# Hand-scheduled attention and mixture-of-experts block: five engine streams with explicit semaphores over four batches

A Trainium2 kernel in raw Bass, reviewed for correctness before it was run.

## The reference

~~~python
import numpy as np
import jax
import jax.numpy as jnp
def _softmax(x, axis=-1):
    return jax.nn.softmax(x, axis=axis)
def _gelu(x):
    return jax.nn.gelu(x, approximate=True)
def _silu(x):
    return jax.nn.silu(x)
def _sigmoid(x):
    return jax.nn.sigmoid(x)
def _layernorm(x, axis=-1, eps=1e-05):
    m = jnp.mean(x, axis=axis, keepdims=True)
    v = jnp.var(x, axis=axis, keepdims=True)
    return (x - m) / jnp.sqrt(v + eps)
def _scatter_add(tgt, idx, src, axis=0):
    return tgt.at[idx].add(src)
def _segment_sum(src, seg, n):
    return jax.ops.segment_sum(src, seg, n)
kernel_name = 'mk_sandwich_d1_jaxref_r8_fa8151'
def setup_inputs(seed: int=0):
    np.random.seed(seed)
    _w = jnp.asarray
    def _L0_attn_setup():
        import jax, jax.numpy as jnp
        import numpy as np
        B, S, D_IN, D_H = (4, 256, 128, 128)
        key = jax.random.key(seed)
        ks = jax.random.split(key, 7)
        s_in = 1.0 / np.sqrt(D_IN)
        x = jax.random.normal(ks[0], (B, S, D_IN), dtype=jnp.float32)
        Wq = jax.random.uniform(ks[1], (D_IN, D_H), jnp.float32, -s_in, s_in)
        Wk = jax.random.uniform(ks[2], (D_IN, D_H), jnp.float32, -s_in, s_in)
        Wv = jax.random.uniform(ks[3], (D_IN, D_H), jnp.float32, -s_in, s_in)
        bq = jax.random.uniform(ks[4], (D_H,), jnp.float32, -s_in, s_in)
        bk = jax.random.uniform(ks[5], (D_H,), jnp.float32, -s_in, s_in)
        bv = jax.random.uniform(ks[6], (D_H,), jnp.float32, -s_in, s_in)
        return {'x': x, 'Wq': Wq, 'bq': bq, 'Wk': Wk, 'bk': bk, 'Wv': Wv, 'bv': bv}
    _L0_attn_in = _L0_attn_setup()
    def _L0_ffn_setup():
        import jax, jax.numpy as jnp
        import numpy as np
        B, S, D, H, M, E, K = (8, 256, 128, 256, 64, 8, 2)
        EH = H // 2
        def _layernorm(x, g, b, eps=1e-05):
            mu = jnp.mean(x, axis=-1, keepdims=True)
            var = jnp.var(x, axis=-1, keepdims=True)
            return (x - mu) * jax.lax.rsqrt(var + eps) * g + b
        key = jax.random.key(seed)
        ks = jax.random.split(key, 16)
        sc = lambda *shape: 1.0 / np.sqrt(shape[0])
        return {'inputs_embeds': jax.random.normal(ks[0], (B, S, D), jnp.float32), 'W_enc': jax.random.normal(ks[1], (D, H), jnp.float32) * sc(D), 'b_enc': jnp.zeros((H,), jnp.float32), 'W_s2c': jax.random.normal(ks[2], (H, M), jnp.float32) * sc(H), 'b_s2c': jnp.zeros((M,), jnp.float32), 'Wr': jax.random.normal(ks[3], (M, E), jnp.float32) * sc(M), 'br': jnp.zeros((E,), jnp.float32), 'W1': jax.random.normal(ks[4], (E, M, EH), jnp.float32) * sc(M), 'b1': jnp.zeros((E, EH), jnp.float32), 'W2': jax.random.normal(ks[5], (E, EH, M), jnp.float32) * sc(EH), 'b2': jnp.zeros((E, M), jnp.float32), 'W_c2s': jax.random.normal(ks[6], (M, H), jnp.float32) * sc(M), 'b_c2s': jnp.zeros((H,), jnp.float32), 'W_dec': jax.random.normal(ks[7], (H, D), jnp.float32) * sc(H), 'b_dec': jnp.zeros((D,), jnp.float32), 'ln_g': jnp.ones((D,), jnp.float32), 'ln_b': jnp.zeros((D,), jnp.float32)}
    _L0_ffn_in = _L0_ffn_setup()
    _d = {'L0_attn_x': _L0_attn_in['x'], 'L0_attn_Wq': _L0_attn_in['Wq'], 'L0_attn_bq': _L0_attn_in['bq'], 'L0_attn_Wk': _L0_attn_in['Wk'], 'L0_attn_bk': _L0_attn_in['bk'], 'L0_attn_Wv': _L0_attn_in['Wv'], 'L0_attn_bv': _L0_attn_in['bv'], 'L0_ffn_W_enc': _L0_ffn_in['W_enc'], 'L0_ffn_b_enc': _L0_ffn_in['b_enc'], 'L0_ffn_W_s2c': _L0_ffn_in['W_s2c'], 'L0_ffn_b_s2c': _L0_ffn_in['b_s2c'], 'L0_ffn_Wr': _L0_ffn_in['Wr'], 'L0_ffn_br': _L0_ffn_in['br'], 'L0_ffn_W1': _L0_ffn_in['W1'], 'L0_ffn_b1': _L0_ffn_in['b1'], 'L0_ffn_W2': _L0_ffn_in['W2'], 'L0_ffn_b2': _L0_ffn_in['b2'], 'L0_ffn_W_c2s': _L0_ffn_in['W_c2s'], 'L0_ffn_b_c2s': _L0_ffn_in['b_c2s'], 'L0_ffn_W_dec': _L0_ffn_in['W_dec'], 'L0_ffn_b_dec': _L0_ffn_in['b_dec'], 'L0_ffn_ln_g': _L0_ffn_in['ln_g'], 'L0_ffn_ln_b': _L0_ffn_in['ln_b']}
    _x0 = _d['L0_attn_x']
    _d['L0_attn_x'] = jax.random.normal(jax.random.fold_in(jax.random.key(seed), 1), (4, 512, 128), dtype=_x0.dtype)
    del _x0
    return _d
def reference(L0_attn_x, L0_attn_Wq, L0_attn_bq, L0_attn_Wk, L0_attn_bk, L0_attn_Wv, L0_attn_bv, L0_ffn_W_enc, L0_ffn_b_enc, L0_ffn_W_s2c, L0_ffn_b_s2c, L0_ffn_Wr, L0_ffn_br, L0_ffn_W1, L0_ffn_b1, L0_ffn_W2, L0_ffn_b2, L0_ffn_W_c2s, L0_ffn_b_c2s, L0_ffn_W_dec, L0_ffn_b_dec, L0_ffn_ln_g, L0_ffn_ln_b):
    def _L0_attn_ref(x, Wq, bq, Wk, bk, Wv, bv):
        import jax, jax.numpy as jnp
        import numpy as np
        B, S, D_IN, D_H = (4, 256, 128, 128)
        q = jnp.einsum('bsd,dh->bsh', x, Wq) + bq
        k = jnp.einsum('bsd,dh->bsh', x, Wk) + bk
        v = jnp.einsum('bsd,dh->bsh', x, Wv) + bv
        scale = jnp.asarray(D_H, x.dtype) ** 0.5
        scores = jnp.einsum('bqh,bkh->bqk', q, k) / scale
        probs = jax.nn.softmax(scores, axis=-1)
        return jnp.einsum('bqk,bkh->bqh', probs, v)
    def _L0_ffn_ref(inputs_embeds, W_enc, b_enc, W_s2c, b_s2c, Wr, br, W1, b1, W2, b2, W_c2s, b_c2s, W_dec, b_dec, ln_g, ln_b):
        import jax, jax.numpy as jnp
        import numpy as np
        B, S, D, H, M, E, K = (8, 256, 128, 256, 64, 8, 2)
        EH = H // 2
        def _layernorm(x, g, b, eps=1e-05):
            mu = jnp.mean(x, axis=-1, keepdims=True)
            var = jnp.var(x, axis=-1, keepdims=True)
            return (x - mu) * jax.lax.rsqrt(var + eps) * g + b
        b, s, d = inputs_embeds.shape
        spikes_enc = jax.nn.sigmoid(inputs_embeds @ W_enc + b_enc)
        flat = spikes_enc.reshape(b * s, -1)
        cont = flat @ W_s2c + b_s2c
        probs = jax.nn.softmax(cont @ Wr + br, axis=-1)
        topk_w, topk_idx = jax.lax.top_k(probs, K)
        topk_w = topk_w / jnp.sum(topk_w, axis=-1, keepdims=True)
        gate = jnp.sum(jax.nn.one_hot(topk_idx, E, dtype=cont.dtype) * topk_w[..., None], axis=1)
        h = jax.nn.relu(jnp.einsum('tm,emh->eth', cont, W1) + b1[:, None, :])
        y = jnp.einsum('eth,ehm->etm', h, W2) + b2[:, None, :]
        expert_out = jnp.einsum('etm,te->tm', y, gate)
        spikes_moe = jax.nn.sigmoid(expert_out @ W_c2s + b_c2s)
        spikes_moe = spikes_moe.reshape(b, s, -1)
        decoded = spikes_moe @ W_dec + b_dec
        return _layernorm(decoded, ln_g, ln_b)
    x = L0_attn_x
    x = x + _layernorm(_L0_attn_ref(_layernorm(x, axis=-1), L0_attn_Wq, L0_attn_bq, L0_attn_Wk, L0_attn_bk, L0_attn_Wv, L0_attn_bv), axis=-1)
    x = x + _layernorm(_L0_ffn_ref(_layernorm(x, axis=-1), L0_ffn_W_enc, L0_ffn_b_enc, L0_ffn_W_s2c, L0_ffn_b_s2c, L0_ffn_Wr, L0_ffn_br, L0_ffn_W1, L0_ffn_b1, L0_ffn_W2, L0_ffn_b2, L0_ffn_W_c2s, L0_ffn_b_c2s, L0_ffn_W_dec, L0_ffn_b_dec, L0_ffn_ln_g, L0_ffn_ln_b), axis=-1)
    return x
_drawn_inputs = setup_inputs
def setup_inputs(seed=0):
    import zlib
    import numpy as np
    out = dict(_drawn_inputs(seed))
    spreads = {'L0_ffn_b_enc': (0.0, 0.8),
     'L0_ffn_b_s2c': (0.0, 0.1),
     'L0_ffn_br': (0.0, 0.1),
     'L0_ffn_b1': (0.0, 0.63),
     'L0_ffn_b2': (0.0, 0.498),
     'L0_ffn_b_c2s': (0.0, 0.274),
     'L0_ffn_b_dec': (0.0, 0.1),
     'L0_ffn_ln_g': (1.0, 0.2),
     'L0_ffn_ln_b': (0.0, 0.1)}
    factors = {'L0_attn_bq': 3.444, 'L0_attn_bk': 64.0}
    for name, (base, spread) in spreads.items():
        noise = np.random.default_rng([zlib.crc32(name.encode()), seed]).standard_normal(out[name].shape)
        drawn = base * np.exp(spread * noise) if base else spread * noise
        out[name] = jnp.asarray(drawn.astype(out[name].dtype))
    for name, factor in factors.items():
        out[name] = (out[name] * factor).astype(out[name].dtype)
    return out
~~~

## The kernel

A first version; none has passed the check yet.

The kernel computes the whole block for four batches of 512 tokens, with one instruction stream per engine and semaphores placed by hand. Attention for batch b+1 and projections for batch b+2 are interleaved with the feed-forward part of batch b, so that the tensor engine has other work while results are evacuated. The eight PSUM banks are split into fixed attention banks and a ring of three for the feed-forward products. Softmax normalisation is folded into the layernorm's epsilon, sigmoid is computed through tanh, and the expert `W1` and c2s weights use high/low float32r splits to keep precision.

~~~python
from contextlib import ExitStack
import concourse.bass as bass
from concourse import mybir
ALU = mybir.AluOpType
ACT = mybir.ActivationFunctionType
AX_X = mybir.AxisListType.X
F32 = mybir.dt.float32
F32R = mybir.dt.float32r
BF16 = mybir.dt.bfloat16
U32 = mybir.dt.uint32
P = 128
EPS = 1e-5
def attention_moe_block(
    nc: bass.Bass,
    x, Wq, bq, Wk, bk, Wv, bv,
    W_enc, b_enc, W_s2c, b_s2c, Wr, br, W1, b1, W2, b2,
    W_c2s, b_c2s, W_dec, b_dec, ln_g, ln_b,
    out,
):
    B, S, D = x.shape
    H = W_enc.shape[1]
    M = W_s2c.shape[1]
    E = Wr.shape[1]
    EH = W1.shape[2]
    T = S // P
    HC = H // P
    assert D == P and EH == P and M == 64 and E == 8 and T * D == 512 and E * M == 512
    SCALE = float(D) ** -0.5
    R_Q, R_K, R_ENC, R_C2S, R_B1 = 0, 1, 2, 2 + HC, 2 + 2 * HC
    R_S2C = R_B1 + E
    ROWS = R_S2C + 1
    x_dram = x.rearrange("b (p t) d -> b p t d", t=T)
    out_dram = out.rearrange("b (p t) d -> b p t d", t=T)
    with ExitStack() as ctx:
        def sb(name, shape, dt=F32):
            return ctx.enter_context(nc.sbuf_tensor(name, shape, dt))
        def psum(name):
            return ctx.enter_context(nc.psum_tensor(name, [P, 512], F32))
        def sem(name):
            return ctx.enter_context(nc.semaphore(name))
        ident = sb("ident", [P, P])
        ones = sb("ones", [P, P])
        ones_bf = sb("ones_bf", [P, P], BF16)
        expert_no = sb("expert_no", [P, E])
        minus_half = sb("minus_half", [P, T])
        wq = sb("wq", [P, D])
        wk = sb("wk", [P, D])
        wv = sb("wv", [P, D])
        bv_all = sb("bv_all", [P, D])
        bias_rows = sb("bias_rows", [ROWS, P])
        bias_cols = sb("bias_cols", [P, ROWS])
        bias_half = sb("bias_half", [P, 2 * HC])
        bq_scaled = sb("bq_scaled", [P, 1])
        w_enc = sb("w_enc", [P, H])
        w_s2c_raw = sb("w_s2c_raw", [P, HC, M])
        w_s2c = sb("w_s2c", [P, HC, 2, M])
        b_cont = sb("b_cont", [P, 1])
        w_r = sb("w_r", [M, E])
        br_all = sb("br_all", [P, E])
        w1_raw = sb("w1_raw", [P, E, EH])
        w1_hi = sb("w1_hi", [P, E, EH], F32R)
        w1_lo = sb("w1_lo", [P, E, EH], F32R)
        w2 = sb("w2", [P, E, M])
        b2_row = sb("b2_row", [P, E * M])
        b2_rest = sb("b2_rest", [P, E * M])
        b2_hi = sb("b2_hi", [P, E * M], BF16)
        b2_mid = sb("b2_mid", [P, E * M], BF16)
        b2_stack = sb("b2_stack", [P, E * M], BF16)
        w_c2s_raw = sb("w_c2s_raw", [P, H])
        w_c2s_hi = sb("w_c2s_hi", [P, H], F32R)
        w_c2s_lo = sb("w_c2s_lo", [P, H], F32R)
        w_dec_raw = sb("w_dec_raw", [P, HC, D])
        w_dec = sb("w_dec", [P, HC, D])
        b_dec_row = sb("b_dec_row", [1, D])
        b_dec_sum = sb("b_dec_sum", [P, D])
        b_dec_rest = sb("b_dec_rest", [P, D])
        b_dec_hi = sb("b_dec_hi", [P, D], BF16)
        b_dec_mid = sb("b_dec_mid", [P, D], BF16)
        b_dec_stack = sb("b_dec_stack", [P, D], BF16)
        g_all = sb("g_all", [P, D])
        b_all = sb("b_all", [P, D])
        x_in = sb("x_in", [P, B, T, D])
        x_mid = sb("x_mid", [P, B, T, D])
        x_out = sb("x_out", [P, B, T, D])
        xn = sb("xn", [P, 2, T, D])
        xnT = sb("xnT", [P, 2, S])
        qT = sb("qT", [P, 2, S])
        kT = sb("kT", [P, 2, S])
        v = sb("v", [P, 2, T, D])
        neg_max = sb("neg_max", [P, 2, T])
        prob_sum = sb("prob_sum", [P, 2, T])
        probs = sb("probs", [P, 2, T, S])
        probsT = sb("probsT", [P, 2, T, T, P])
        attn = sb("attn", [P, 2, T, D])
        hn = sb("hn", [P, 2, T, D])
        hT = sb("hT", [P, 2, S])
        spikes = sb("spikes", [P, 2, HC, S])
        cont = sb("cont", [P, 2, S])
        cont_parts = sb("cont_parts", [P, 2, S], F32R)
        logits = sb("logits", [P, 2, T, E])
        top = sb("top", [P, 2, T, 8])
        top_no = sb("top_no", [P, 2, T, 8], U32)
        top_diff = sb("top_diff", [P, 2, T])
        e2 = sb("e2", [P, 2, T])
        e_sum = sb("e_sum", [P, 2, T])
        w_first = sb("w_first", [P, 2, T])
        w_second = sb("w_second", [P, 2, T])
        pick1 = sb("pick1", [P, 2, T, E])
        pick2 = sb("pick2", [P, 2, T, E])
        gate = sb("gate", [P, 2, T, E])
        hidden = sb("hidden", [P, E, S])
        gated = sb("gated", [P, 2, E, M])
        moe = sb("moe", [P, 2, T, 2, M])
        moe_parts = sb("moe_parts", [P, 2, S], F32R)
        spikes2 = sb("spikes2", [P, 2, HC, S])
        z1 = sb("z1", [P, 2, T, D])
        z = sb("z", [P, 2, T, D])
        zn = sb("zn", [P, 2, T, D])
        LN_X, LN_ATT, LN_MID, LN_DEC, LN_Z = range(5)
        stats = sb("stats", [P, 5, 2, T, 6])
        mean_var = sb("mean_var", [P, 5, 2, T, 2])
        eps_term = sb("eps_term", [P, 2, T])
        var_eps = sb("var_eps", [P, 5, 2, T])
        rstd = sb("rstd", [P, 5, 2, T])
        ps_s = [psum("ps_s0"), psum("ps_s1")]
        ps_t = psum("ps_t")
        ps_a = psum("ps_a")
        ps_o = psum("ps_o")
        ring = [psum("ps_f0"), psum("ps_f1"), psum("ps_f2")]
        F_HT, F_ENC, F_CONT, F_LOGIT, F_H = 0, 1, 1 + HC, 2 + HC, 3 + HC
        F_Y = F_H + E
        F_MT = F_Y + T
        F_C2S = F_MT + 1
        F_DEC = F_C2S + HC
        assert (F_DEC + 1) % 3 == 0
        def slot(product):
            return ring[product % 3]
        d_x = [sem(f"d_x{b}") for b in range(B)]
        d_qkv = sem("d_qkv")
        d_rows = sem("d_rows")
        d_enc = sem("d_enc")
        d_s2c = sem("d_s2c")
        d_router = sem("d_router")
        d_w1 = sem("d_w1")
        d_w2 = sem("d_w2")
        d_b2 = sem("d_b2")
        d_c2s = sem("d_c2s")
        d_dec = sem("d_dec")
        d_ln = sem("d_ln")
        d_out = sem("d_out")
        g_zero = sem("g_zero")
        g_const = sem("g_const")
        g_s2c = sem("g_s2c")
        g_dec = sem("g_dec")
        g_zero_rows = sem("g_zero_rows")
        g_eps = [sem(f"g_eps{n}") for n in range(5)]
        g_rstd = [sem(f"g_rstd{n}") for n in range(5)]
        pe_bias = sem("pe_bias")
        pe_bcont = sem("pe_bcont")
        pe_bdec = sem("pe_bdec")
        pe_xnT = sem("pe_xnT")
        pe_q = sem("pe_q")
        pe_k = sem("pe_k")
        pe_v = sem("pe_v")
        pe_s = sem("pe_s")
        pe_pT = sem("pe_pT")
        pe_o = sem("pe_o")
        pe_hT = sem("pe_hT")
        pe_enc = sem("pe_enc")
        pe_cont = sem("pe_cont")
        pe_logit = sem("pe_logit")
        pe_h = sem("pe_h")
        pe_y = sem("pe_y")
        pe_moeT = sem("pe_moeT")
        pe_c2s = sem("pe_c2s")
        pe_dec = sem("pe_dec")
        a_xnT = sem("a_xnT")
        a_q = sem("a_q")
        a_k = sem("a_k")
        a_exp = sem("a_exp")
        a_pT = sem("a_pT")
        a_hT = sem("a_hT")
        a_enc = sem("a_enc")
        a_cont = sem("a_cont")
        a_e2 = sem("a_e2")
        a_h = sem("a_h")
        a_c2s = sem("a_c2s")
        v_bias = sem("v_bias")
        v_bias2 = sem("v_bias2")
        v_bcont = sem("v_bcont")
        v_w1 = sem("v_w1")
        v_c2s = sem("v_c2s")
        v_b2 = sem("v_b2")
        v_bdec = sem("v_bdec")
        v_stats = [sem(f"v_stats{n}") for n in range(5)]
        v_mv = [sem(f"v_mv{n}") for n in range(5)]
        v_xn = sem("v_xn")
        v_v = sem("v_v")
        v_max = sem("v_max")
        v_epst = sem("v_epst")
        v_attn = sem("v_attn")
        v_mid = sem("v_mid")
        v_hn = sem("v_hn")
        v_hi = sem("v_hi")
        v_cont = sem("v_cont")
        v_logit = sem("v_logit")
        v_top = sem("v_top")
        v_topno = sem("v_topno")
        v_diff = sem("v_diff")
        v_gate = sem("v_gate")
        v_gated = sem("v_gated")
        v_moe = sem("v_moe")
        v_mhi = sem("v_mhi")
        v_mparts = sem("v_mparts")
        v_z1 = sem("v_z1")
        v_z = sem("v_z")
        v_zn = sem("v_zn")
        v_out = sem("v_out")
        block = ctx.enter_context(nc.Block())
        @block.sync
        def _(sp):
            for b in range(B):
                sp.dma_start(x_in[:, b], x_dram[b]).then_inc(d_x[b], 16)
                if b == 0:
                    sp.dma_start(wk[:, :], Wk).then_inc(d_qkv, 16)
                    sp.dma_start(wv[:, :], Wv).then_inc(d_qkv, 16)
            sp.dma_start(w_s2c_raw[:, :, :], W_s2c.rearrange("(c p) m -> p c m", p=P)).then_inc(d_s2c, 16)
            for half in range(2):
                sp.dma_start(w1_raw[half * M:(half + 1) * M], W1.rearrange("e m h -> m e h")).then_inc(d_w1, 16)
            sp.dma_start(w2[:, :, :], W2.rearrange("e h m -> h e m")).then_inc(d_w2, 16)
            sp.dma_start(w_dec_raw[:, :, :], W_dec.rearrange("(c p) d -> p c d", p=P)).then_inc(d_dec, 16)
            sp.dma_start(b_dec_row[:, :], b_dec.rearrange("(a d) -> a d", a=1)).then_inc(d_dec, 16)
            for half in range(2):
                sp.dma_start(w_c2s_raw[half * M:(half + 1) * M], W_c2s).then_inc(d_c2s, 16)
            for b in range(B):
                sp.wait_ge(v_out, b + 1)
                sp.dma_start(out_dram[b], x_out[:, b]).then_inc(d_out, 16)
            sp.wait_ge(d_out, 16 * B)
        @block.gpsimd
        def _(pool):
            nc.gpsimd.memset(ident[:, :], 0.0).then_inc(g_zero, 1)
            nc.gpsimd.memset(minus_half[:, :], -0.5).then_inc(g_const, 1)
            pool.wait_ge(g_zero, 1)
            nc.gpsimd.affine_select(out=ident[:, :], in_=ident[:, :], compare_op=ALU.not_equal, fill=1.0, base=0,
                                    pattern=[[-1, P]], channel_multiplier=1).then_inc(g_const, 1)
            def inverse_std(n, b):
                pool.wait_ge(v_mv[n], T * (b + 1))
                variance = mean_var[:, n, b % 2, :, 1]
                if n == LN_ATT:
                    pool.wait_ge(v_epst, b + 1)
                    nc.gpsimd.tensor_tensor(var_eps[:, n, b % 2], variance, eps_term[:, b % 2], ALU.add).then_inc(
                        g_eps[n], 1)
                else:
                    nc.gpsimd.tensor_scalar(var_eps[:, n, b % 2], variance, EPS, None, ALU.add).then_inc(g_eps[n], 1)
                pool.wait_ge(g_eps[n], b + 1)
                nc.gpsimd.tensor_tensor(rstd[:, n, b % 2], var_eps[:, n, b % 2], minus_half[:, :], ALU.pow).then_inc(
                    g_rstd[n], 1)
            nc.gpsimd.memset(b_dec_stack[:, :], 0.0).then_inc(g_zero_rows, 1)
            nc.gpsimd.memset(b2_stack[:, :], 0.0).then_inc(g_zero_rows, 1)
            nc.gpsimd.memset(b2_row[:, :], 0.0).then_inc(g_zero_rows, 1)
            pool.wait_ge(g_zero_rows, 3)
            for row in (0, 32, 64):
                pool.dma_start(b2_row[row:row + 1, :], b2.rearrange("(a e) m -> a (e m)", a=1)).then_inc(d_b2, 16)
            inverse_std(LN_X, 0)
            nc.gpsimd.memset(ones[:, :], 1.0).then_inc(g_const, 1)
            nc.gpsimd.memset(ones_bf[:, :], 1.0).then_inc(g_const, 1)
            for e in range(E):
                nc.gpsimd.memset(expert_no[:, e:e + 1], float(e)).then_inc(g_const, 1)
            pool.wait_ge(d_s2c, 16)
            for half in range(2):
                nc.gpsimd.tensor_scalar(w_s2c[:, :, half], w_s2c_raw[:, :, :], 0.5, None, ALU.mult).then_inc(g_s2c, 1)
            inverse_std(LN_X, 1)
            pool.wait_ge(d_dec, 32)
            nc.gpsimd.tensor_scalar(w_dec[:, :, :], w_dec_raw[:, :, :], 0.5, None, ALU.mult).then_inc(g_dec, 1)
            inverse_std(LN_ATT, 0)
            inverse_std(LN_MID, 0)
            for b in range(B):
                if b >= 1:
                    inverse_std(LN_DEC, b - 1)
                    inverse_std(LN_Z, b - 1)
                if b + 2 < B:
                    inverse_std(LN_X, b + 2)
                if b + 1 < B:
                    inverse_std(LN_ATT, b + 1)
                    inverse_std(LN_MID, b + 1)
            inverse_std(LN_DEC, B - 1)
            inverse_std(LN_Z, B - 1)
        @block.scalar
        def _(act):
            act.dma_start(wq[:, :], Wq).then_inc(d_qkv, 16)
            for row, vec in ((R_Q, bq), (R_K, bk)):
                act.dma_start(bias_rows[row:row + 1, :], vec.rearrange("(a d) -> a d", a=1)).then_inc(d_rows, 16)
            for row, vec in ((R_ENC, b_enc), (R_C2S, b_c2s)):
                act.dma_start(bias_rows[row:row + HC, :], vec.rearrange("(a d) -> a d", a=HC)).then_inc(d_rows, 16)
            act.dma_start(bias_rows[R_B1:R_B1 + E, :], b1).then_inc(d_rows, 16)
            for half in range(2):
                act.dma_start(bias_rows[R_S2C:R_S2C + 1, half * M:(half + 1) * M],
                              b_s2c.rearrange("(a d) -> a d", a=1)).then_inc(d_rows, 16)
            act.dma_start(bv_all[:, :], bv.partition_broadcast(P)).then_inc(d_qkv, 16)
            act.dma_start(w_enc[:, :], W_enc).then_inc(d_enc, 16)
            act.dma_start(w_r[:, :], Wr).then_inc(d_router, 16)
            act.dma_start(br_all[:, :], br.partition_broadcast(P)).then_inc(d_router, 16)
            act.dma_start(g_all[:, :], ln_g.partition_broadcast(P)).then_inc(d_ln, 16)
            act.dma_start(b_all[:, :], ln_b.partition_broadcast(P)).then_inc(d_ln, 16)
            def xnT_out(b):
                act.wait_ge(pe_xnT, b + 1)
                nc.scalar.activation(xnT[:, b % 2], ps_a[:, :], ACT.Identity).then_inc(a_xnT, 1)
            def q_out(b):
                act.wait_ge(pe_q, b + 1)
                nc.scalar.activation(qT[:, b % 2], ps_a[:, :], ACT.Identity, bias=bq_scaled[:, :],
                                     scale=SCALE).then_inc(a_q, 1)
            def k_out(b):
                act.wait_ge(pe_k, b + 1)
                nc.scalar.activation(kT[:, b % 2], ps_a[:, :], ACT.Identity,
                                     bias=bias_cols[:, R_K:R_K + 1]).then_inc(a_k, 1)
            def exps(b, t):
                act.wait_ge(v_max, T * b + t + 1)
                nc.scalar.activation(probs[:, b % 2, t], ps_s[t % 2][:, :], ACT.Exp, bias=neg_max[:, b % 2, t:t + 1],
                                     accum_out=prob_sum[:, b % 2, t:t + 1]).then_inc(a_exp, 1)
            def pT_out(b, t):
                act.wait_ge(pe_pT, T * b + t + 1)
                nc.scalar.activation(probsT[:, b % 2, t], ps_t[:, :].rearrange("p (k q) -> p k q", k=T),
                                     ACT.Identity).then_inc(a_pT, 1)
            def hT_out(b):
                act.wait_ge(pe_hT, b + 1)
                nc.scalar.activation(hT[:, b % 2], slot(F_HT)[:, :], ACT.Identity).then_inc(a_hT, 1)
            def encode(b, c):
                act.wait_ge(pe_enc, HC * b + c + 1)
                nc.scalar.activation(spikes[:, b % 2, c], slot(F_ENC + c)[:, :], ACT.Tanh,
                                     bias=bias_half[:, c:c + 1], scale=0.5).then_inc(a_enc, 1)
            def cont_out(b):
                act.wait_ge(pe_cont, b + 1)
                if b == 0:
                    act.wait_ge(v_bcont, 1)
                nc.scalar.activation(cont[:, b % 2], slot(F_CONT)[:, :], ACT.Identity,
                                     bias=b_cont[:, :]).then_inc(a_cont, 1)
            def second_exp(b):
                act.wait_ge(v_diff, b + 1)
                nc.scalar.activation(e2[:, b % 2], top_diff[:, b % 2], ACT.Exp).then_inc(a_e2, 1)
            def relu(b, e):
                act.wait_ge(pe_h, E * b + e + 1)
                if e == 0 and b >= 1:
                    act.wait_ge(pe_y, T * b)
                nc.scalar.activation(hidden[:, e], slot(F_H + e)[:, :], ACT.Relu,
                                     bias=bias_cols[:, R_B1 + e:R_B1 + e + 1]).then_inc(a_h, 1)
            def spike(b, c):
                act.wait_ge(pe_c2s, HC * b + c + 1)
                nc.scalar.activation(spikes2[:, b % 2, c], slot(F_C2S + c)[:, :], ACT.Tanh,
                                     bias=bias_half[:, HC + c:HC + c + 1], scale=0.5).then_inc(a_c2s, 1)
            xnT_out(0)
            act.wait_ge(v_bias2, 3)
            q_out(0)
            k_out(0)
            for t in range(T):
                exps(0, t)
                pT_out(0, t)
            xnT_out(1)
            q_out(1)
            k_out(1)
            for b in range(B):
                more, more2 = b + 1 < B, b + 2 < B
                hT_out(b)
                encode(b, 0)
                if more:
                    exps(b + 1, 0)
                encode(b, 1)
                cont_out(b)
                if more:
                    exps(b + 1, 1)
                    pT_out(b + 1, 0)
                relu(b, 0)
                relu(b, 1)
                second_exp(b)
                relu(b, 2)
                relu(b, 3)
                if more:
                    exps(b + 1, 2)
                    pT_out(b + 1, 1)
                relu(b, 4)
                relu(b, 5)
                if more:
                    exps(b + 1, 3)
                relu(b, 6)
                relu(b, 7)
                if more:
                    pT_out(b + 1, 2)
                    pT_out(b + 1, 3)
                if more2:
                    xnT_out(b + 2)
                    q_out(b + 2)
                    k_out(b + 2)
                for c in range(HC):
                    spike(b, c)
        @block.tensor
        def _(pe):
            def turn_x(b):
                pe.wait_ge(v_xn, T * (b + 1))
                if b == 0:
                    pe.wait_ge(g_const, 2)
                else:
                    pe.wait_ge(v_v, b)
                for t in range(T):
                    mm = nc.tensor.transpose(ps_a[:, t * P:(t + 1) * P], xn[:, b % 2, t], ident[:, :])
                mm.then_inc(pe_xnT, 1)
            def project_q(b):
                pe.wait_ge(a_xnT, b + 1)
                if b == 0:
                    pe.wait_ge(d_qkv, 64)
                nc.tensor.matmul(ps_a[:, :], wq[:, :], xnT[:, b % 2], start=True, stop=True).then_inc(pe_q, 1)
            def project_k(b):
                pe.wait_ge(a_q, b + 1)
                nc.tensor.matmul(ps_a[:, :], wk[:, :], xnT[:, b % 2], start=True, stop=True).then_inc(pe_k, 1)
            def project_v(b):
                pe.wait_ge(a_k, b + 1)
                for t in range(T):
                    mm = nc.tensor.matmul(ps_a[:, t * P:(t + 1) * P], xnT[:, b % 2, t * P:(t + 1) * P], wv[:, :],
                                          start=True, stop=True)
                mm.then_inc(pe_v, 1)
            def scores(b, t):
                if t == 0:
                    pe.wait_ge(a_k, b + 1)
                if T * b + t >= 2:
                    pe.wait_ge(a_exp, T * b + t - 1)
                nc.tensor.matmul(ps_s[t % 2][:, :], qT[:, b % 2, t * P:(t + 1) * P], kT[:, b % 2],
                                 start=True, stop=True).then_inc(pe_s, 1)
            def turn_probs(b, t):
                pe.wait_ge(a_exp, T * b + t + 1)
                if T * b + t >= 1:
                    pe.wait_ge(a_pT, T * b + t)
                for k in range(T):
                    mm = nc.tensor.transpose(ps_t[:, k * P:(k + 1) * P], probs[:, b % 2, t, k * P:(k + 1) * P],
                                             ident[:, :])
                mm.then_inc(pe_pT, 1)
            def attend(b, t):
                pe.wait_ge(a_pT, T * b + t + 1)
                if t == 0:
                    pe.wait_ge(v_v, b + 1)
                    if b >= 1:
                        pe.wait_ge(v_attn, T * b)
                for k in range(T):
                    mm = nc.tensor.matmul(ps_o[:, t * P:(t + 1) * P], probsT[:, b % 2, t, k], v[:, b % 2, k],
                                          start=(k == 0), stop=(k == T - 1))
                if t == T - 1:
                    mm.then_inc(pe_o, 1)
            def turn_h(b):
                pe.wait_ge(v_hn, T * (b + 1))
                if b >= 1:
                    pe.wait_ge(a_c2s, HC * b - 1)
                for t in range(T):
                    mm = nc.tensor.transpose(slot(F_HT)[:, t * P:(t + 1) * P], hn[:, b % 2, t], ident[:, :])
                mm.then_inc(pe_hT, 1)
            def encode(b, c):
                pe.wait_ge(a_hT, b + 1)
                if b == 0:
                    pe.wait_ge(d_enc, 16)
                elif c == 0:
                    pe.wait_ge(a_c2s, HC * b)
                else:
                    pe.wait_ge(v_z1, T * b)
                nc.tensor.matmul(slot(F_ENC + c)[:, :], w_enc[:, c * P:(c + 1) * P], hT[:, b % 2],
                                 start=True, stop=True).then_inc(pe_enc, 1)
            def to_cont(b):
                pe.wait_ge(a_enc, HC * (b + 1))
                for c in range(HC):
                    mm = nc.tensor.matmul(slot(F_CONT)[:, :], w_s2c[:, c], spikes[:, b % 2, c],
                                          start=(c == 0), stop=(c == HC - 1))
                mm.then_inc(pe_cont, 1)
            def route(b):
                pe.wait_ge(a_cont, b + 1)
                if b == 0:
                    pe.wait_ge(d_router, 32)
                for t in range(T):
                    mm = nc.tensor.matmul(slot(F_LOGIT)[:, t * E:(t + 1) * E], cont[0:M, b % 2, t * P:(t + 1) * P],
                                          w_r[:, :], start=True, stop=True)
                mm.then_inc(pe_logit, 1)
            def hidden_units(b, e):
                if e == 0:
                    pe.wait_ge(v_cont, b + 1)
                    if b == 0:
                        pe.wait_ge(v_w1, 2)
                if e == 1:
                    pe.wait_ge(a_cont, b + 1)
                if e == 2:
                    pe.wait_ge(v_logit, b + 1)
                if e >= 3:
                    pe.wait_ge(a_h, E * b + e - 2)
                nc.tensor.matmul(slot(F_H + e)[:, :], w1_hi[:, e], cont_parts[:, b % 2], start=True, stop=False)
                nc.tensor.matmul(slot(F_H + e)[:, :], w1_lo[:, e], cont_parts[:, b % 2], start=False,
                                 stop=True).then_inc(pe_h, 1)
            def expert_out(b, t):
                if t == 0:
                    pe.wait_ge(a_h, E * (b + 1))
                    if b == 0:
                        pe.wait_ge(d_w2, 16)
                        pe.wait_ge(v_b2, 8)
                if t == T - 1:
                    pe.wait_ge(v_gated, T * b + 1)
                y = slot(F_Y + t)
                nc.tensor.matmul(y[:, :], ones_bf[:, :], b2_stack[:, :], start=True, stop=False)
                for e in range(E):
                    mm = nc.tensor.matmul(y[:, e * M:(e + 1) * M], hidden[:, e, t * P:(t + 1) * P], w2[:, e],
                                          start=False, stop=(e == E - 1))
                mm.then_inc(pe_y, 1)
            def turn_moe(b):
                pe.wait_ge(v_moe, 2 * T * (b + 1))
                for t in range(T):
                    mm = nc.tensor.transpose(slot(F_MT)[:, t * P:(t + 1) * P],
                                             moe[:, b % 2, t].rearrange("p a m -> p (a m)"), ident[:, :])
                mm.then_inc(pe_moeT, 1)
            def to_spikes(b, c):
                pe.wait_ge(v_mparts, b + 1)
                if b == 0:
                    pe.wait_ge(v_c2s, 2)
                nc.tensor.matmul(slot(F_C2S + c)[:, :], w_c2s_hi[:, c * P:(c + 1) * P], moe_parts[:, b % 2],
                                 start=True, stop=False)
                nc.tensor.matmul(slot(F_C2S + c)[:, :], w_c2s_lo[:, c * P:(c + 1) * P], moe_parts[:, b % 2],
                                 start=False, stop=True).then_inc(pe_c2s, 1)
            def decode(b):
                pe.wait_ge(a_c2s, HC * (b + 1))
                if b == 0:
                    pe.wait_ge(v_bdec, 9)
                for t in range(T):
                    d = slot(F_DEC)[:, t * P:(t + 1) * P]
                    nc.tensor.matmul(d, ones_bf[:, :], b_dec_stack[:, :], start=True, stop=False)
                    for c in range(HC):
                        mm = nc.tensor.matmul(d, spikes2[:, b % 2, c, t * P:(t + 1) * P], w_dec[:, c],
                                              start=False, stop=(c == HC - 1))
                mm.then_inc(pe_dec, 1)
            pe.wait_ge(d_rows, 16 * 7)
            pe.wait_ge(g_const, 2)
            nc.tensor.transpose(ps_t[:, 0:ROWS], bias_rows[:, :], ident[0:ROWS, 0:ROWS]).then_inc(pe_bias, 1)
            turn_x(0)
            project_q(0)
            project_k(0)
            project_v(0)
            pe.wait_ge(g_s2c, 2)
            pe.wait_ge(g_const, 4)
            for c in range(HC):
                mm = nc.tensor.matmul(ps_o[:, 0:1], w_s2c[:, c], ones[:, 0:1], start=(c == 0), stop=(c == HC - 1))
            mm.then_inc(pe_bcont, 1)
            pe.wait_ge(v_bias, 1)
            for t in range(T):
                scores(0, t)
                turn_probs(0, t)
                if t == 0:
                    turn_x(1)
                if t == 1:
                    project_q(1)
                if t == 2:
                    project_k(1)
                    pe.wait_ge(v_bcont, 1)
                attend(0, t)
            project_v(1)
            pe.wait_ge(g_dec, 1)
            for c in range(HC):
                nc.tensor.matmul(ps_t[:, 0:D], ones[:, :], w_dec[:, c], start=(c == 0), stop=False)
            nc.tensor.matmul(ps_t[:, 0:D], ones[0:1, :], b_dec_row[:, :], start=False, stop=True).then_inc(pe_bdec, 1)
            pe.wait_ge(v_bdec, 2)
            for b in range(B):
                n, m = b + 1, b + 2
                more, more2 = n < B, m < B
                turn_h(b)
                if more:
                    scores(n, 0)
                encode(b, 0)
                encode(b, 1)
                if more:
                    scores(n, 1)
                to_cont(b)
                if more:
                    turn_probs(n, 0)
                route(b)
                hidden_units(b, 0)
                hidden_units(b, 1)
                if more:
                    attend(n, 0)
                hidden_units(b, 2)
                if more:
                    scores(n, 2)
                hidden_units(b, 3)
                if more:
                    turn_probs(n, 1)
                hidden_units(b, 4)
                hidden_units(b, 5)
                if more:
                    attend(n, 1)
                    scores(n, 3)
                hidden_units(b, 6)
                hidden_units(b, 7)
                if more:
                    turn_probs(n, 2)
                expert_out(b, 0)
                if more:
                    attend(n, 2)
                    turn_probs(n, 3)
                expert_out(b, 1)
                if more2:
                    turn_x(m)
                if more:
                    attend(n, 3)
                expert_out(b, 2)
                if more2:
                    project_q(m)
                expert_out(b, 3)
                if more2:
                    project_k(m)
                turn_moe(b)
                if more2:
                    project_v(m)
                for c in range(HC):
                    to_spikes(b, c)
                decode(b)
        @block.vector
        def _(dve):
            def statistics(n, b, source):
                for t in range(T):
                    nc.vector.bn_stats(stats[:, n, b % 2, t], source(t)).then_inc(v_stats[n], 1)
                for t in range(T):
                    dve.wait_ge(v_stats[n], T * b + t + 1)
                    nc.vector.bn_aggr(mean_var[:, n, b % 2, t], stats[:, n, b % 2, t]).then_inc(v_mv[n], 1)
            def mean(n, b, t):
                return mean_var[:, n, b % 2, t, 0:1]
            def inv(n, b, t):
                return rstd[:, n, b % 2, t:t + 1]
            def x_stats(b):
                dve.wait_ge(d_x[b], 16)
                statistics(LN_X, b, lambda t: x_in[:, b, t])
            def x_norm(b):
                dve.wait_ge(g_rstd[LN_X], b + 1)
                for t in range(T):
                    nc.vector.tensor_scalar(xn[:, b % 2, t], x_in[:, b, t], mean(LN_X, b, t), inv(LN_X, b, t),
                                            ALU.subtract, ALU.mult).then_inc(v_xn, 1)
            def v_out_(b):
                dve.wait_ge(pe_v, b + 1)
                nc.vector.tensor_tensor(v[:, b % 2], ps_a[:, :].rearrange("p (t d) -> p t d", t=T),
                                        bv_all[:, :].unsqueeze(1).to_broadcast([P, T, D]), ALU.add).then_inc(v_v, 1)
            def row_max(b, t):
                dve.wait_ge(pe_s, T * b + t + 1)
                nc.vector.tensor_reduce(neg_max[:, b % 2, t:t + 1], ps_s[t % 2][:, :], AX_X, ALU.max,
                                        negate=True).then_inc(v_max, 1)
            def attn_stats(b):
                dve.wait_ge(a_exp, T * (b + 1))
                nc.vector.scalar_tensor_tensor(eps_term[:, b % 2], prob_sum[:, b % 2], EPS, prob_sum[:, b % 2],
                                               ALU.mult, ALU.mult).then_inc(v_epst, 1)
                dve.wait_ge(pe_o, b + 1)
                statistics(LN_ATT, b, lambda t: ps_o[:, t * P:(t + 1) * P])
            def attn_norm(b):
                dve.wait_ge(g_rstd[LN_ATT], b + 1)
                for t in range(T):
                    nc.vector.tensor_scalar(attn[:, b % 2, t], ps_o[:, t * P:(t + 1) * P], mean(LN_ATT, b, t),
                                            inv(LN_ATT, b, t), ALU.subtract, ALU.mult).then_inc(v_attn, 1)
                dve.wait_ge(v_attn, T * (b + 1))
                nc.vector.tensor_tensor(x_mid[:, b], attn[:, b % 2], x_in[:, b], ALU.add).then_inc(v_mid, 1)
            def mid_stats(b):
                dve.wait_ge(v_mid, b + 1)
                statistics(LN_MID, b, lambda t: x_mid[:, b, t])
            def mid_norm(b):
                dve.wait_ge(g_rstd[LN_MID], b + 1)
                for t in range(T):
                    nc.vector.tensor_scalar(hn[:, b % 2, t], x_mid[:, b, t], mean(LN_MID, b, t), inv(LN_MID, b, t),
                                            ALU.subtract, ALU.mult).then_inc(v_hn, 1)
            def split_cont(b):
                dve.wait_ge(a_cont, b + 1)
                nc.vector.tensor_copy(cont_parts[:, b % 2], cont[:, b % 2]).then_inc(v_hi, 1)
                dve.wait_ge(v_hi, b + 1)
                nc.vector.tensor_tensor(cont_parts[M:P, b % 2], cont[M:P, b % 2],
                                        cont_parts[M:P, b % 2].bitcast(F32), ALU.subtract).then_inc(v_cont, 1)
            def router_top(b):
                i = b % 2
                dve.wait_ge(pe_logit, b + 1)
                nc.vector.tensor_tensor(logits[:, i], slot(F_LOGIT)[:, 0:T * E].rearrange("p (t e) -> p t e", t=T),
                                        br_all[:, :].unsqueeze(1).to_broadcast([P, T, E]), ALU.add).then_inc(v_logit, 1)
                dve.wait_ge(v_logit, b + 1)
                for t in range(T):
                    nc.vector.max(top[:, i, t], logits[:, i, t]).then_inc(v_top, 1)
                for t in range(T):
                    dve.wait_ge(v_top, T * b + t + 1)
                    nc.vector.max_index(top_no[:, i, t], top[:, i, t], logits[:, i, t]).then_inc(v_topno, 1)
                nc.vector.tensor_tensor(top_diff[:, i], top[:, i, :, 1], top[:, i, :, 0], ALU.subtract).then_inc(v_diff, 1)
            def router_gates(b):
                i = b % 2
                def wide(w):
                    return w[:, i].unsqueeze(2).to_broadcast([P, T, E])
                count = 9 * b
                dve.wait_ge(v_topno, T * (b + 1))
                for pick, j in ((pick1, 0), (pick2, 1)):
                    nc.vector.tensor_tensor(pick[:, i], expert_no[:, :].unsqueeze(1).to_broadcast([P, T, E]),
                                            top_no[:, i, :, j:j + 1].to_broadcast([P, T, E]),
                                            ALU.is_equal).then_inc(v_gate, 1)
                dve.wait_ge(a_e2, b + 1)
                nc.vector.tensor_scalar(e_sum[:, i], e2[:, i], 1.0, None, ALU.add).then_inc(v_gate, 1)
                dve.wait_ge(v_gate, count + 3)
                nc.vector.reciprocal(w_first[:, i], e_sum[:, i]).then_inc(v_gate, 1)
                dve.wait_ge(v_gate, count + 4)
                nc.vector.tensor_tensor(w_second[:, i], e2[:, i], w_first[:, i], ALU.mult).then_inc(v_gate, 1)
                nc.vector.tensor_tensor(pick1[:, i], pick1[:, i], wide(w_first), ALU.mult).then_inc(v_gate, 1)
                dve.wait_ge(v_gate, count + 5)
                nc.vector.tensor_tensor(pick2[:, i], pick2[:, i], wide(w_second), ALU.mult).then_inc(v_gate, 1)
                dve.wait_ge(v_gate, count + 7)
                nc.vector.tensor_tensor(gate[:, i], pick1[:, i], pick2[:, i], ALU.add).then_inc(v_gate, 2)
            def combine(b, t):
                n = T * b + t
                dve.wait_ge(pe_y, n + 1)
                dve.wait_ge(v_gate, 9 * (b + 1))
                if n >= 2:
                    dve.wait_ge(v_moe, 2 * n - 2)
                nc.vector.tensor_tensor(gated[:, n % 2], slot(F_Y + t)[:, :].rearrange("p (e m) -> p e m", e=E),
                                        gate[:, b % 2, t].unsqueeze(2).to_broadcast([P, E, M]),
                                        ALU.mult).then_inc(v_gated, 1)
                dve.wait_ge(v_gated, n + 1)
                nc.vector.tensor_reduce(moe[:, b % 2, t, 0], gated[:, n % 2].rearrange("p e m -> p m e"), AX_X,
                                        ALU.add).then_inc(v_moe, 1)
                dve.wait_ge(v_moe, 2 * n + 1)
                nc.vector.tensor_copy(moe[:, b % 2, t, 1], moe[:, b % 2, t, 0]).then_inc(v_moe, 1)
            def split_moe(b):
                dve.wait_ge(pe_moeT, b + 1)
                nc.vector.tensor_copy(moe_parts[:, b % 2], slot(F_MT)[:, :]).then_inc(v_mhi, 1)
                dve.wait_ge(v_mhi, b + 1)
                nc.vector.tensor_tensor(moe_parts[M:P, b % 2], slot(F_MT)[M:P, :],
                                        moe_parts[M:P, b % 2].bitcast(F32), ALU.subtract).then_inc(v_mparts, 1)
            def dec_stats(b):
                dve.wait_ge(pe_dec, b + 1)
                statistics(LN_DEC, b, lambda t: slot(F_DEC)[:, t * P:(t + 1) * P])
                for t in range(T):
                    dve.wait_ge(v_mv[LN_DEC], T * b + t + 1)
                    nc.vector.scalar_tensor_tensor(z1[:, b % 2, t], slot(F_DEC)[:, t * P:(t + 1) * P],
                                                   mean(LN_DEC, b, t), g_all[:, :], ALU.subtract,
                                                   ALU.mult).then_inc(v_z1, 1)
            def dec_norm(b):
                dve.wait_ge(g_rstd[LN_DEC], b + 1)
                for t in range(T):
                    dve.wait_ge(v_z1, T * b + t + 1)
                    nc.vector.scalar_tensor_tensor(z[:, b % 2, t], z1[:, b % 2, t], inv(LN_DEC, b, t), b_all[:, :],
                                                   ALU.mult, ALU.add).then_inc(v_z, 1)
            def z_stats(b):
                dve.wait_ge(v_z, T * (b + 1))
                statistics(LN_Z, b, lambda t: z[:, b % 2, t])
            def z_norm(b):
                dve.wait_ge(g_rstd[LN_Z], b + 1)
                for t in range(T):
                    nc.vector.tensor_scalar(zn[:, b % 2, t], z[:, b % 2, t], mean(LN_Z, b, t), inv(LN_Z, b, t),
                                            ALU.subtract, ALU.mult).then_inc(v_zn, 1)
                dve.wait_ge(v_zn, T * (b + 1))
                nc.vector.tensor_tensor(x_out[:, b], zn[:, b % 2], x_mid[:, b], ALU.add).then_inc(v_out, 1)
            x_stats(0)
            dve.wait_ge(pe_bias, 1)
            nc.vector.tensor_copy(bias_cols[:, :], ps_t[:, 0:ROWS]).then_inc(v_bias, 1)
            dve.wait_ge(v_bias, 1)
            nc.vector.tensor_scalar(bq_scaled[:, :], bias_cols[:, R_Q:R_Q + 1], SCALE, None, ALU.mult).then_inc(v_bias2, 1)
            nc.vector.tensor_scalar(bias_half[:, 0:HC], bias_cols[:, R_ENC:R_ENC + HC], 0.5, None,
                                    ALU.mult).then_inc(v_bias2, 1)
            nc.vector.tensor_scalar(bias_half[:, HC:2 * HC], bias_cols[:, R_C2S:R_C2S + HC], 0.5, None,
                                    ALU.mult).then_inc(v_bias2, 1)
            x_norm(0)
            x_stats(1)
            v_out_(0)
            x_norm(1)
            dve.wait_ge(pe_bcont, 1)
            nc.vector.tensor_tensor(b_cont[:, :], ps_o[:, 0:1], bias_cols[:, R_S2C:R_S2C + 1], ALU.add).then_inc(
                v_bcont, 1)
            row_max(0, 0)
            dve.wait_ge(d_w1, 32)
            nc.vector.tensor_copy(w1_hi[:, :, :], w1_raw[:, :, :]).then_inc(v_w1, 1)
            row_max(0, 1)
            dve.wait_ge(v_w1, 1)
            nc.vector.tensor_tensor(w1_lo[:, :, :], w1_raw[:, :, :], w1_hi[:, :, :].bitcast(F32),
                                    ALU.subtract).then_inc(v_w1, 1)
            row_max(0, 2)
            dve.wait_ge(d_c2s, 32)
            nc.vector.tensor_copy(w_c2s_hi[:, :], w_c2s_raw[:, :]).then_inc(v_c2s, 1)
            dve.wait_ge(v_c2s, 1)
            nc.vector.tensor_tensor(w_c2s_lo[:, :], w_c2s_raw[:, :], w_c2s_hi[:, :].bitcast(F32),
                                    ALU.subtract).then_inc(v_c2s, 1)
            row_max(0, 3)
            def split_row(row, rest, hi, mid, stack, s, base):
                nc.vector.tensor_copy(hi, row).then_inc(s, 1)
                dve.wait_ge(s, base + 1)
                nc.vector.tensor_tensor(rest, row, hi, ALU.subtract).then_inc(s, 1)
                dve.wait_ge(s, base + 2)
                nc.vector.tensor_copy(mid, rest).then_inc(s, 1)
                dve.wait_ge(s, base + 3)
                nc.vector.tensor_copy(stack[0:1], hi[0:1]).then_inc(s, 1)
                nc.vector.tensor_copy(stack[32:33], mid[32:33]).then_inc(s, 1)
                nc.vector.tensor_tensor(stack[64:65], rest[64:65], mid[64:65], ALU.subtract).then_inc(s, 1)
            dve.wait_ge(d_b2, 48)
            dve.wait_ge(g_zero_rows, 3)
            split_row(b2_row[:, :], b2_rest[:, :], b2_hi[:, :], b2_mid[:, :], b2_stack[:, :], v_b2, 0)
            v_out_(1)
            attn_stats(0)
            dve.wait_ge(pe_bdec, 1)
            nc.vector.tensor_copy(b_dec_sum[:, :], ps_t[:, 0:D]).then_inc(v_bdec, 2)
            attn_norm(0)
            mid_stats(0)
            dve.wait_ge(v_bdec, 2)
            split_row(b_dec_sum[:, :], b_dec_rest[:, :], b_dec_hi[:, :], b_dec_mid[:, :], b_dec_stack[:, :], v_bdec, 2)
            mid_norm(0)
            dve.wait_ge(v_b2, 6)
            dve.wait_ge(v_bdec, 8)
            dve.wait_ge(d_ln, 32)
            nc.vector.tensor_copy(b2_rest[0:1, 0:1], b2_row[0:1, 0:1]).then_inc(v_b2, 2)
            nc.vector.tensor_copy(b_dec_rest[0:1, 0:1], b2_row[0:1, 0:1]).then_inc(v_bdec, 1)
            for b in range(B):
                n, m = b + 1, b + 2
                more, more2 = n < B, m < B
                if b >= 1:
                    dec_stats(b - 1)
                if more:
                    row_max(n, 0)
                if b >= 1:
                    dec_norm(b - 1)
                if more:
                    row_max(n, 1)
                if b >= 1:
                    z_stats(b - 1)
                split_cont(b)
                if b >= 1:
                    z_norm(b - 1)
                router_top(b)
                if more:
                    row_max(n, 2)
                router_gates(b)
                if more2:
                    x_stats(m)
                if more:
                    row_max(n, 3)
                if more2:
                    x_norm(m)
                combine(b, 0)
                combine(b, 1)
                if more:
                    attn_stats(n)
                combine(b, 2)
                if more:
                    attn_norm(n)
                combine(b, 3)
                if more:
                    mid_stats(n)
                split_moe(b)
                if more2:
                    v_out_(m)
                if more:
                    mid_norm(n)
            dec_stats(B - 1)
            dec_norm(B - 1)
            z_stats(B - 1)
            z_norm(B - 1)
_INS = ["L0_attn_x", "L0_attn_Wq", "L0_attn_bq", "L0_attn_Wk", "L0_attn_bk", "L0_attn_Wv", "L0_attn_bv",
        "L0_ffn_W_enc", "L0_ffn_b_enc", "L0_ffn_W_s2c", "L0_ffn_b_s2c", "L0_ffn_Wr", "L0_ffn_br", "L0_ffn_W1",
        "L0_ffn_b1", "L0_ffn_W2", "L0_ffn_b2", "L0_ffn_W_c2s", "L0_ffn_b_c2s", "L0_ffn_W_dec", "L0_ffn_b_dec",
        "L0_ffn_ln_g", "L0_ffn_ln_b"]
def kernel(**inputs):
    import numpy as _np
    import concourse.bacc as _bacc
    from concourse import mybir as _mybir
    from concourse.bass_utils import run_bass_kernel_spmd as _run
    nc = _bacc.Bacc("TRN2", target_bir_lowering=False, num_devices=1)
    arrays, args = {}, []
    for name in _INS:
        a = _np.ascontiguousarray(inputs[name])
        arrays[f"in_{name}"] = a
        args.append(nc.dram_tensor(f"in_{name}", a.shape, _mybir.dt.from_np(a.dtype), kind="ExternalInput").ap())
    shape = tuple(inputs["L0_attn_x"].shape)
    args.append(nc.dram_tensor("out", shape, _mybir.dt.float32, kind="ExternalOutput").ap())
    attention_moe_block(nc, *args)
    r = _run(nc, [arrays], core_ids=[0])
    return r.results[0]["out"]
~~~

## The check

The check is the build for the chip, then a run in the instruction-level simulator with its race detector on. The run must end, and the outputs must be finite and agree with the reference within bounds. The ways it can end:

A. it passes
B. a data race: two accesses to the same memory (SBUF, PSUM or DRAM) that nothing orders, a PSUM bank conflict among them
C. a semaphore race: a wait that different increments can meet, or an increment or clear that is not ordered with a wait and can change what the wait sees
D. deadlock or hang: instructions wait on each other for ever, whether the build finds the cycle, the simulator stops, or the run times out
E. NaN or inf turns up in an output or on the way
F. wrong values: finite, but they differ from the reference by more than the check allows
G. a read of memory that was never written or still holds another tile's data, or an access out of bounds
H. the build refuses the kernel: no space, an operand or instruction that the hardware rules do not allow, or a check of the builder such as low-precision accumulation
I. the chip stops the program with an error

## The review, before the run

**Order of waits in the prologue (least trusted).** The main loop interleaves the engines consistently, but the prologue uses a different order on PE and ACT.

- PE runs `scores(0, t)`, `turn_probs(0, t)`, an extra step, then `attend(0, t)` for each t. The extra step is `turn_x(1)` at t=0, `project_q(1)` at t=1 and `project_k(1)` at t=2.
- `project_q(1)` begins with `pe.wait_ge(a_xnT, b + 1)`, which is `a_xnT >= 2`.
- Only `xnT_out` increments `a_xnT`. ACT runs `xnT_out(0)`, `q_out(0)`, `k_out(0)`, all four pairs of `exps(0, t)` and `pT_out(0, t)`, and only then `xnT_out(1)`.

With numbers:
- PE at t=1 has issued `scores(0,0)` and `scores(0,1)`, so `pe_s` is 2. It stops at `a_xnT >= 2` with `a_xnT` at 1.
- ACT finishes `exps(0,1)` and `pT_out(0,1)`, then stops in `exps(0,2)` at `act.wait_ge(v_max, T * b + t + 1)`, which is 3.
- DVE supplies that third increment from `row_max(0, 2)`, which waits for `pe_s >= 3`.
- The third `pe_s` comes from `scores(0, 2)`, which sits behind `project_q(1)` in the PE stream.

The cycle is PE → ACT → DVE → PE. Each stream blocks in order at its wait, and no other instruction increments these three semaphores. Pool then stays at `v_mv[LN_ATT] >= 4` and SP at `v_out >= 1`. `project_k(1)` at t=2 has the same shape, since `q_out(1)` also follows all four exps.

**Main-loop order.** ACT places `xnT_out(b + 2)` after `pT_out(b + 1, 3)`. PE places `project_q(m)` after `turn_probs(n, 3)`, and all four `scores(n, *)` precede it. No cycle there. `encode(b, 1)` waits for `v_z1 >= T*b`, which DVE supplies from `dec_stats(b-1)` before any later wait.

**Ring banks.** Products 0 to 20 map to three banks, and the 21 products repeat evenly. Each reuse waits for the reader three products back:
- `turn_h` waits for `a_c2s >= HC*b - 1`.
- `encode` waits for `a_c2s` or `v_z1`.
- Hidden units e >= 3 wait for `a_h >= E*b + e - 2`.
- The last expert output waits for `v_gated >= T*b + 1`.
- `decode` sits behind `v_mparts`.

**Fixed banks.** `ps_a` alternates through `a_xnT`, `a_q`, `a_k` and `v_v`. `ps_s` is guarded by `a_exp` two scores back. `ps_t` is guarded by `a_pT`, `v_bias` and `v_bdec`. `ps_o` first holds the column sum for `b_cont`, and `pe.wait_ge(v_bcont, 1)` comes only at t=2, after `attend(0, 0)`. That DVE read precedes `row_max(0, 0)`, and the chain `v_max`, `a_exp`, `pe_pT`, `a_pT` orders `attend(0, 0)` after it through DVE's in-order queue.

**Accumulation.** Groups in one bank finish before the next `start=True`. The PSUM page says such a start clears written bits and leaves data, so the finished columns survive. Expert sums continue on bits set by the full-width bias matmul.

**Counts.** `d_qkv` reaches 64, `d_rows` 112, `d_b2` 48 and `d_dec` 32, each waited at its full total. `v_b2` ends at 8, `v_bdec` at 9, and `v_gate` gains 9 per batch.

**Double buffers.** `xn`, `qT`, `probs`, `cont_parts`, `moe` and `spikes2` are rewritten two batches later, behind a wait that follows the last reader. `hidden` is single and guarded by `pe_y >= T*b`. `expert_no` has no direct DVE wait, but its memsets precede the second `g_rstd[LN_X]` in Pool order.

**Space and numerics.** SBUF needs about 195 KB per partition, inside the roughly 208 KiB the SBUF page gives, and PSUM uses all eight banks. The folded epsilon `EPS * sum^2`, the tanh form and the two-way gate match the reference. Routing stays in fp32.

**Build risk.** The three-dimensional `w_s2c[:, c]` stationary operand, float32r outputs and `then_inc(..., 2)` are small doubts.

Chances: A 2%, B 4%, C 2%, D 84%, E 1%, F 1%, G 1%, H 4%, I 1%.

Forecast: D

## The result

The version deadlocked.

~~~text
DeadlockException: Deadlock detected!
simulate(): machine quiescent with 45 timeline(s) still parked — deadlock:
  core 0 I-114: parked on SemWait { wait: SyncWait { sync_type: semaphore, id: 174, ant_name: Some("v_mv1"), wait_mode: sem_ge_imm, wait_value: Some(4), wait_reg: None }, receive_overhead_ns: 8 }
  core 0 I-1198: parked on SemWait { wait: SyncWait { sync_type: semaphore, id: 138, ant_name: Some("pe_s"), wait_mode: sem_ge_imm, wait_value: Some(3), wait_reg: None }, receive_overhead_ns: 7 }
  core 0 I-1200: parked on DeviceAcquire { device: Engine { engine: DVE, component: WAIT_STAGE }, role: OTHER, parts: DeviceParts { mask: 65535, mode: 0 } }
  core 0 I-1202: parked on DeviceAcquire { device: Engine { engine: DVE, component: WAIT_STAGE }, role: OTHER, parts: DeviceParts { mask: 65535, mode: 0 } }
  core 0 I-1204: parked on DeviceAcquire { device: Engine { engine: DVE, component: WAIT_STAGE }, role: OTHER, parts: DeviceParts { mask: 65535, mode: 0 } }
  core 0 I-1206: parked on DeviceAcquire { device: Engine { engine: DVE, component: WAIT_STAGE }, role: OTHER, parts: DeviceParts { mask: 65535, mode: 0 } }
  core 0 I-221: parked on DeviceAcquire { device: Engine { engine: Activation, component: WAIT_STAGE }, role: OTHER, parts: DeviceParts { mask: 65535, mode: 0 } }
  core 0 I-221: parked on SemWait { wait: SyncWait { sync_type: semaphore, id: 180, ant_name: Some("v_max"), wait_mode: sem_ge_imm, wait_value: Some(3), wait_reg: None }, receive_overhead_ns: 8 }
  core 0 I-223: parked on DeviceAcquire { device: Engine { engine: Activation, component: WAIT_STAGE }, role: OTHER, parts: DeviceParts { mask: 65535, mode: 0 } }
  core 0 I-225: parked on DeviceAcquire { device: Engine { engine: Activation, component: WAIT_STAGE }, role: OTHER, parts: DeviceParts { mask: 65535, mode: 0 } }
  core 0 I-227: parked on DeviceAcquire { device: Engine { engine: Activation, component: WAIT_STAGE }, role: OTHER, parts: DeviceParts { mask: 65535, mode: 0 } }
  core 0 I-229: parked on DeviceAcquire { device: Engine { engine: Activation, component: WAIT_STAGE }, role: OTHER, parts: DeviceParts { mask: 65535, mode: 0 } }
  core 0 I-231: parked on DeviceAcquire { device: Engine { engine: Activation, component: WAIT_STAGE }, role: OTHER, parts: DeviceParts { mask: 65535, mode: 0 } }
  core 0 I-233: parked on DeviceAcquire { device: Engine { engine: Activation, component: WAIT_STAGE }, role: OTHER, parts: DeviceParts { mask: 65535, mode: 0 } }
[cut]
~~~

## The repair

A later version passed the same check. Against the failing version:

~~~diff
--- before.py
+++ after.py
@@ -351,12 +351,17 @@
             act.wait_ge(v_bias2, 3)
             q_out(0)
             k_out(0)
-            for t in range(T):
-                exps(0, t)
-                pT_out(0, t)
+            exps(0, 0)
             xnT_out(1)
+            pT_out(0, 0)
+            exps(0, 1)
             q_out(1)
+            pT_out(0, 1)
+            exps(0, 2)
             k_out(1)
+            pT_out(0, 2)
+            exps(0, 3)
+            pT_out(0, 3)
             for b in range(B):
                 more, more2 = b + 1 < B, b + 2 < B
                 hT_out(b)
@@ -539,18 +544,23 @@
                 mm = nc.tensor.matmul(ps_o[:, 0:1], w_s2c[:, c], ones[:, 0:1], start=(c == 0), stop=(c == HC - 1))
             mm.then_inc(pe_bcont, 1)
             pe.wait_ge(v_bias, 1)
-            for t in range(T):
-                scores(0, t)
-                turn_probs(0, t)
-                if t == 0:
-                    turn_x(1)
-                if t == 1:
-                    project_q(1)
-                if t == 2:
-                    project_k(1)
-                    pe.wait_ge(v_bcont, 1)
-                attend(0, t)
+            scores(0, 0)
+            scores(0, 1)
+            turn_x(1)
+            turn_probs(0, 0)
+            scores(0, 2)
+            project_q(1)
+            pe.wait_ge(v_bcont, 1)
+            attend(0, 0)
+            turn_probs(0, 1)
+            scores(0, 3)
+            project_k(1)
+            attend(0, 1)
+            turn_probs(0, 2)
             project_v(1)
+            attend(0, 2)
+            turn_probs(0, 3)
+            attend(0, 3)
             pe.wait_ge(g_dec, 1)
             for c in range(HC):
                 nc.tensor.matmul(ps_t[:, 0:D], ones[:, :], w_dec[:, c], start=(c == 0), stop=False)
~~~

## Which parts matter

Each of these was run through the same check:

- only the part of the repair at lines 354 to 360 (from `for t in range(T):`) of the failing version: passed the check
- only the part of the repair at lines 542 to 554 (from `for t in range(T):`) of the failing version: deadlocked, as before

## Why

The fault is a disagreement in order between two prologue loops.

On PE the loop `for t in range(T):` runs `scores(0, t)`, `turn_probs(0, t)`, one extra step, then `attend(0, t)`. The extra step is `turn_x(1)` at t=0, `project_q(1)` at t=1 and `project_k(1)` at t=2. On ACT the loop runs `exps(0, t)` and `pT_out(0, t)` for all four t, and only then come `xnT_out(1)`, `q_out(1)` and `k_out(1)`.

Here is each stream in code order at the point where it stops:

- **PE** has passed `scores(0, 0)` and `scores(0, 1)`, so `pe_s` is 2. Next is `project_q(1)`, whose `pe.wait_ge(a_xnT, b + 1)` asks for 2. `scores(0, 2)` comes after it.
- **ACT** has passed `xnT_out(0)`, so `a_xnT` is 1, and the exp and evacuation pairs for t=0 and t=1. Next is `exps(0, 2)`, whose `act.wait_ge(v_max, T * b + t + 1)` asks for 3. `xnT_out(1)`, which would give the second `a_xnT`, comes after it.
- **DVE** has passed `row_max(0, 0)` and `row_max(0, 1)`, so `v_max` is 2. Next is `row_max(0, 2)`, which asks for `pe_s` 3.

So PE waits for ACT, ACT for DVE, and DVE for PE. Each needed increment lies behind the wait at which its own stream has stopped.

The message shows two of the three links: `pe_s` with value 3, with DVE entries queued, and `v_max` with value 3 on I-221. The first entry, `v_mv1` with value 4, is a consequence. It is Pool in `inverse_std(LN_ATT, 0)`, waiting for statistics that DVE issues only after `row_max(0, 3)`. The PE entry is not in the printed part of the log, so the `a_xnT` link comes from the code.

The ACT part of the repair, at lines 354 to 360, is the cure, because alone it passed the check. It puts `xnT_out(1)` after `exps(0, 0)`, `q_out(1)` after `exps(0, 1)` and `k_out(1)` after `exps(0, 2)`. With the old PE loop, `turn_x(1)` follows `turn_probs(0, 0)`, which needs only the first exp. ACT can therefore reach `xnT_out(1)` and be served, and `a_xnT` is 2 before PE stops for it.

The same holds one step later. `turn_probs(0, 1)`, which stands before `project_q(1)`, needs two exps and one `a_pT`, and `project_q(1)` needs `a_xnT` 2. ACT issues all of these before `q_out(1)`, so `project_q(1)` can run and serve it. `project_k(1)`, which waits for `a_q` 2, would have closed a second cycle of the same shape. The new place of `q_out(1)` removes that one too. The cycle is gone through order alone: no wait was dropped, so the check is not merely silenced.

The PE part, at lines 542 to 554, is not needed. Alone it deadlocked. Its message is not printed, but the code gives a place. With the new PE order, `turn_probs(0, 1)` stands after `project_q(1)`. The old ACT order reaches `pT_out(0, 1)`, which needs `pe_pT` 2, before `xnT_out(1)`. PE waits for `a_xnT` 2 and ACT waits for `pe_pT` 2.

The PE part also moves `pe.wait_ge(v_bcont, 1)` ahead of `attend(0, 0)`. The run with only the ACT part kept the old place and passed with the race detector on, so that move fixes nothing the check sees.

What the evidence does not settle is whether the new PE order is faster (no times are printed), and whether moving only `xnT_out(1)` and `q_out(1)`, with `k_out(1)` left at the end, would do (not run).

## On a chip

The chip would very likely hang as well, until the execute times out (not run on a chip). The code gives three streams that each stop at a wait whose increment lies behind another stopped stream, and the Trainium skill's "Debugging Trainium Hangs" lists an unsatisfiable set of semaphore waits as a usual cause of a kernel hang.

## The review in hindsight

The review was right, and for the right reason. The step that decided it was to compare two streams position by position, not each wait alone: PE "stops at `a_xnT >= 2` with `a_xnT` at 1", while ACT issues `xnT_out(1)` only after all four exp pairs. It then followed ACT's stop to `v_max` 3 and DVE's to `pe_s` 3, the two values in the message, and predicted Pool's stop at `v_mv[LN_ATT] >= 4`.

It also saw that `project_k(1)` has the same shape, and it found no cycle in the main loop. The run with only the ACT part agrees, since it left the main loop alone and passed. That run also bears out its argument that `attend(0, 0)` is ordered after the `b_cont` read without the later wait.

One sentence is loose: "no other instruction increments these three semaphores". Later calls such as `scores(0, 3)`, `row_max(0, 3)` and `xnT_out(b + 2)` do increment them. The argument holds because they sit further back in the stopped streams.

## What to carry to other kernels

When work for the next batch is interleaved by hand into one engine's stream, write the consumer engine's order beside it. For every wait, check that the producing instruction does not stand behind a wait that depends, directly or through a third engine as here, on something later in the waiting stream. Check the prologue separately, since here the main loop's order was sound and the prologue's was not. Reordering one engine alone may or may not cure it: the new PE order deadlocked with the old ACT order, while the new ACT order passed with the old PE order.
